# A change to a kernel

A Trainium2 kernel in Tile for eight cores. Each change is traced through the code before it is run; then its result is given, and at the end why.

## The reference

~~~python
import numpy as np
import jax
import jax.numpy as jnp
def _softmax(x, axis=-1):
    return jax.nn.softmax(x, axis=axis)
def _gelu(x):
    return jax.nn.gelu(x, approximate=True)
def _silu(x):
    return jax.nn.silu(x)
def _sigmoid(x):
    return jax.nn.sigmoid(x)
def _layernorm(x, axis=-1, eps=1e-05):
    m = jnp.mean(x, axis=axis, keepdims=True)
    v = jnp.var(x, axis=axis, keepdims=True)
    return (x - m) / jnp.sqrt(v + eps)
def _scatter_add(tgt, idx, src, axis=0):
    return tgt.at[idx].add(src)
def _segment_sum(src, seg, n):
    return jax.ops.segment_sum(src, seg, n)
kernel_name = 'mk_seq_preln_d1_jaxref_r8_7d34bc'
def setup_float32(seed: int=0):
    np.random.seed(seed)
    _w = jnp.asarray
    def _L0_attn_setup():
        import jax, jax.numpy as jnp
        import numpy as np
        key = jax.random.key(0)
        k1, k2, k3 = jax.random.split(key, 3)
        N, S, D = (8, 256, 128)
        x = jax.random.normal(k1, (N, S, D), dtype=jnp.float32)
        std = np.sqrt(2.0 / D).astype(np.float32)
        w_lhs = jax.random.normal(k2, (1, 1, D), dtype=jnp.float32) * std
        w_rhs = jax.random.normal(k3, (1, 1, D), dtype=jnp.float32) * std
        return {'x': x, 'w_lhs': w_lhs, 'w_rhs': w_rhs}
    _L0_attn_in = _L0_attn_setup()
    def _L0_ffn_setup():
        import math
        import jax, jax.numpy as jnp
        import numpy as np
        TOP_K = 2
        _GELU_C = math.sqrt(2.0 / math.pi)
        def gelu_new(x):
            return 0.5 * x * (1.0 + jnp.tanh(_GELU_C * (x + 0.044715 * x * x * x)))
        key = jax.random.key(0)
        ks = jax.random.split(key, 6)
        B, T, C, E, H = (2, 256, 128, 8, 512)
        s_in = 1.0 / math.sqrt(C)
        s_hid = 1.0 / math.sqrt(H)
        return {'x': jax.random.normal(ks[0], (B, T, C), dtype=jnp.float32), 'router_w': jax.random.normal(ks[1], (E, C), dtype=jnp.float32) * s_in, 'w_fc': jax.random.normal(ks[2], (E, C, H), dtype=jnp.float32) * s_in, 'b_fc': jax.random.normal(ks[3], (E, H), dtype=jnp.float32) * 0.02, 'w_proj': jax.random.normal(ks[4], (E, H, C), dtype=jnp.float32) * s_hid, 'b_proj': jax.random.normal(ks[5], (E, C), dtype=jnp.float32) * 0.02}
    _L0_ffn_in = _L0_ffn_setup()
    _d = {'L0_attn_x': _L0_attn_in['x'], 'L0_attn_w_lhs': _L0_attn_in['w_lhs'], 'L0_attn_w_rhs': _L0_attn_in['w_rhs'], 'L0_ffn_router_w': _L0_ffn_in['router_w'], 'L0_ffn_w_fc': _L0_ffn_in['w_fc'], 'L0_ffn_b_fc': _L0_ffn_in['b_fc'], 'L0_ffn_w_proj': _L0_ffn_in['w_proj'], 'L0_ffn_b_proj': _L0_ffn_in['b_proj']}
    _x0 = _d['L0_attn_x']
    _d['L0_attn_x'] = jax.random.normal(jax.random.fold_in(jax.random.key(0), 1), (4, 1024, 128), dtype=_x0.dtype)
    del _x0
    return _d
def reference_float32(L0_attn_x, L0_attn_w_lhs, L0_attn_w_rhs, L0_ffn_router_w, L0_ffn_w_fc, L0_ffn_b_fc, L0_ffn_w_proj, L0_ffn_b_proj):
    def _L0_attn_ref(x, w_lhs, w_rhs):
        import jax, jax.numpy as jnp
        import numpy as np
        lhs = x * w_lhs
        rhs = x * w_rhs
        scores = jnp.einsum('nsd,ntd->nst', lhs, rhs)
        attn = jax.nn.softmax(scores, axis=2)
        return jnp.einsum('nst,ntd->nsd', attn, x)
    def _L0_ffn_ref(x, router_w, w_fc, b_fc, w_proj, b_proj):
        import math
        import jax, jax.numpy as jnp
        import numpy as np
        TOP_K = 2
        _GELU_C = math.sqrt(2.0 / math.pi)
        def gelu_new(x):
            return 0.5 * x * (1.0 + jnp.tanh(_GELU_C * (x + 0.044715 * x * x * x)))
        B, T, C = x.shape
        E = router_w.shape[0]
        N = B * T
        xf = x.reshape(N, C)
        logits = xf @ router_w.T
        probs = jax.nn.softmax(logits, axis=-1)
        topk_probs, topk_idx = jax.lax.top_k(probs, TOP_K)
        topk_probs = topk_probs / jnp.sum(topk_probs, axis=-1, keepdims=True)
        combine = jnp.zeros((N, E), dtype=x.dtype).at[jnp.arange(N)[:, None], topk_idx].add(topk_probs)
        h = gelu_new(jnp.einsum('nc,ech->neh', xf, w_fc) + b_fc)
        out = jnp.einsum('neh,ehc->nec', h, w_proj) + b_proj
        y = jnp.einsum('nec,ne->nc', out, combine)
        return y.reshape(B, T, C)
    x = L0_attn_x
    x = x + _L0_attn_ref(_layernorm(x, axis=-1), L0_attn_w_lhs, L0_attn_w_rhs)
    x = x + _L0_ffn_ref(_layernorm(x, axis=-1), L0_ffn_router_w, L0_ffn_w_fc, L0_ffn_b_fc, L0_ffn_w_proj, L0_ffn_b_proj)
    return x
_drawn_inputs = setup_float32
def setup_float32(seed=0):
    import zlib
    import numpy as np
    out = dict(_drawn_inputs(seed))
    spreads = {}
    factors = {'L0_ffn_b_fc': 6.116, 'L0_ffn_b_proj': 4.093}
    for name, (base, spread) in spreads.items():
        noise = np.random.default_rng([zlib.crc32(name.encode()), seed]).standard_normal(out[name].shape)
        drawn = base * np.exp(spread * noise) if base else spread * noise
        out[name] = jnp.asarray(drawn.astype(out[name].dtype))
    for name, factor in factors.items():
        out[name] = (out[name] * factor).astype(out[name].dtype)
    return out
def setup_inputs():
    return {k: jnp.asarray(v).astype(jnp.bfloat16) for k, v in setup_float32(0).items()}
def reference(**inputs):
    out = reference_float32(**{k: v.astype(jnp.float32) for k, v in inputs.items()})
    return jax.tree.map(lambda v: v.astype(jnp.bfloat16), out)
~~~

## The kernel

This version passes the check below.

~~~python
from contextlib import ExitStack
import concourse.bass as bass
from concourse import mybir
from concourse.masks import make_identity
F32 = mybir.dt.float32
BF = mybir.dt.bfloat16
ACT = mybir.ActivationFunctionType
ALU = mybir.AluOpType
ET = mybir.EngineType
PSUM = bass.MemoryType.PSUM
AXX = mybir.AxisListType.X
def input_shard_spec():
    return {"L0_attn_x": (("core_a", "core_b"), None, None)}
def kernel(tc, ins, outs):
    nc = tc.nc
    x = ins["L0_attn_x"]
    wl, wr = ins["L0_attn_w_lhs"], ins["L0_attn_w_rhs"]
    rw = ins["L0_ffn_router_w"]
    wfc, bfc = ins["L0_ffn_w_fc"], ins["L0_ffn_b_fc"]
    wpj, bpj = ins["L0_ffn_w_proj"], ins["L0_ffn_b_proj"]
    out = outs[0]
    with tc.tile_pool(name="sb", bufs=1) as sb, tc.tile_pool(name="wk", bufs=3) as wk, \
         tc.tile_pool(name="psB", bufs=2, space=PSUM) as psB, \
         tc.tile_pool(name="psC", bufs=2, space=PSUM) as psC, \
         ExitStack() as ffn_pools, ExitStack() as attn_pools, \
         tc.manual_schedule(engines={ET.PE, ET.Activation, ET.DVE, ET.SP, ET.Pool}):
        S = lambda shape, dt, name: sb.tile(shape, dt, name=name)
        psA = attn_pools.enter_context(tc.tile_pool(name="psA", bufs=4, space=PSUM))
        warm = S([128, 512], BF, "warm")
        nc.vector.memset(warm[:], 0.0)
        pw0 = psA.tile([128, 512], F32, name="pw0", tag="a")
        def warmup(n, w=512):
            for _ in range(n):
                nc.tensor.matmul(pw0[:, 0:w], lhsT=warm[:, 0:128], rhs=warm[:, 0:w], start=True, stop=True)
        warmup(5)
        xs = S([128, 2, 384], BF, "xs")
        xs3 = S([128, 2, 128], BF, "xs3")
        xv = x.rearrange("n (h t) d -> (n h) t d", h=2)
        nc.sync.dma_start(out=xs[:], in_=xv[:, 0:384, :].rearrange("h (p j) d -> p h (j d)", j=3))
        for t in range(2):
            (nc.sync, nc.scalar)[t].dma_start(out=xs3[64 * t:64 * t + 64], in_=xv[:, 384 + t:512:2, :].rearrange("h q d -> q h d"))
        wlr = S([128, 2], BF, "wlr")
        nc.scalar.dma_start(out=wlr[:, 0:1], in_=wl.rearrange("a b d -> d (a b)"))
        nc.scalar.dma_start(out=wlr[:, 1:2], in_=wr.rearrange("a b d -> d (a b)"))
        nc.scalar.preload_act_table_set("natural_log_exp_and_others")
        w1r = S([128, 8, 512], BF, "w1r")
        w1b = S([128, 8, 512], BF, "w1b")
        w1 = S([128, 8, 512], BF, "w1")
        w2 = S([128, 8, 4, 128], BF, "w2")
        bps = S([8, 128], BF, "bps")
        wfcv = wfc.rearrange("e c h -> c e h")
        for q in range(2):
            es = slice(4 * q, 4 * q + 4)
            nc.sync.dma_start(out=w1r[:, es, :], in_=wfcv[:, es, :])
            nc.sync.dma_start(out=w1b[:, es, :], in_=wfcv[0:1, es, :].broadcast_to([128, 4, 512]))
        nc.sync.dma_start(out=w2[:], in_=wpj.rearrange("e (p j) c -> p e j c", j=4))
        nc.sync.dma_start(out=bps[:], in_=bpj[:, :])
        rws = S([8, 128], BF, "rws")
        nc.gpsimd.dma_start(out=rws[:], in_=rw[:, :])
        wrow = S([1, 2, 128], BF, "wrow")
        nc.gpsimd.dma_start(out=wrow[:, 0, :], in_=wl.rearrange("a b d -> a (b d)"))
        nc.gpsimd.dma_start(out=wrow[:, 1, :], in_=wr.rearrange("a b d -> a (b d)"))
        own = nc.vector.snap(nc.vector.partition_id() % 2)
        wprod = S([1, 128], F32, "wprod")
        wmax = S([1, 1], F32, "wmax")
        flag = S([1, 1], mybir.dt.int32, "flag")
        guard_engines = [ET.PE, ET.Activation, ET.DVE, ET.Pool, ET.SP]
        guard_regs = nc.alloc_registers("guard", engines=guard_engines)
        def guard_flag():
            nc.vector.tensor_tensor(wprod[:], wrow[:, 0, :], wrow[:, 1, :], op=ALU.mult)
            nc.vector.tensor_reduce(wmax[:], wprod[:], axis=AXX, op=ALU.max, apply_absolute_value=True)
            nc.vector.tensor_scalar(flag[:], wmax[:], 128.0, 60.0, op0=ALU.mult, op1=ALU.is_gt)
        def guard_load(*engines):
            for e in engines:
                nc.engines[e].reg_load(guard_regs[e], flag[0:1, 0:1])
        ident = S([128, 128], BF, "ident")
        make_identity(nc, ident[:])
        center = S([128, 128], BF, "center")
        nc.gpsimd.tensor_scalar(center[:], ident[:], 1.0 / 128, None, op0=ALU.subtract)
        mhalf = S([128, 8], F32, "mhalf")
        nc.gpsimd.memset(mhalf[:], -0.5)
        iot = S([128, 8], F32, "iot")
        nc.gpsimd.iota(iot[:], pattern=[[1, 8]], base=0, channel_multiplier=0, allow_small_or_imprecise_dtypes=True)
        xn = S([128, 8, 146], BF, "xn")
        nc.gpsimd.memset(xn[:, :, 128:129], 1.0)
        eps = S([128, 1], F32, "eps")
        nc.gpsimd.memset(eps[:], 1e-5)
        xn2 = S([128, 4, 128], BF, "xn2")
        nc.gpsimd.memset(xn2[:, :, 0:1], 1.0)
        wcol = S([128, 1], F32, "wcol")
        nc.gpsimd.tensor_tensor(wcol[:], wlr[:, 0:1], wlr[:, 1:2], op=ALU.mult)
        st = S([128, 8, 6], F32, "st")
        mv = S([128, 8, 2], F32, "mv")
        rstd = S([128, 8], F32, "rstd")
        kT = S([128, 8, 128], BF, "kT")
        qT = S([128, 512], BF, "qT")
        def src(k):
            half = own if k < 4 else 1 - own
            j = k % 4
            if j == 3:
                return xs3[:, bass.ds(half, 1), :].rearrange("p a d -> p (a d)")
            return xs[:, bass.ds(half, 1), 128 * j:128 * j + 128].rearrange("p a d -> p (a d)")
        def rstd_act(r, v):
            nc.scalar.activation(r, v, ACT.Ln, bias=eps[:, 0:1])
            nc.scalar.activation(r, r, ACT.Exp, scale=-0.5)
        def bn(lo, hi):
            for k in range(lo, hi):
                nc.vector.bn_stats(st[:, k, :], src(k))
        def aggr(lo, hi):
            for k in range(lo, hi):
                nc.vector.bn_aggr(mv[:, k, :], st[:, k, :])
        def norm(k):
            nc.vector.tensor_scalar(xn[:, k, 0:128], src(k), mv[:, k, 0:1], rstd[:, k:k + 1],
                                    op0=ALU.subtract, op1=ALU.mult)
        pxT = psA.tile([128, 8, 128], BF, name="pxT", tag="a")
        xT = S([128, 8, 128], BF, "xT")
        rwT = S([128, 8], BF, "rwT")
        rwf = S([128, 8], F32, "rwf")
        rwp = S([128, 2, 8], BF, "rwp")
        L0 = S([128, 4, 8], F32, "L0")
        def x_T(js):
            for h in range(2):
                for j in js:
                    nc.tensor.transpose(pxT[:, 4 * h + j, :], xs3[:, h, :] if j == 3 else xs[:, h, 128 * j:128 * j + 128], ident[:])
        def router_rows(lhs, out):
            for q in range(2):
                nc.tensor.matmul(out, lhsT=lhs, rhs=rwp[:, q, :], start=(q == 0), stop=(q == 1))
        def xn_pair(lo, hi, p):
            nc.vector.tensor_copy(xn[:, lo:hi, 129:137], p)
        def xn_pair_lo(lo, hi, p):
            nc.vector.tensor_tensor(xn[:, lo:hi, 137:145], p, xn[:, lo:hi, 129:137], op=ALU.subtract)
        x_T((0, 1, 2))
        prw = psB.tile([128, 8], BF, name="prw", tag="b")
        nc.tensor.transpose(prw[:], rws[:], ident[0:8, 0:8])
        warmup(1)
        x_T((3,))
        warmup(1)
        bn(0, 3)
        bn(4, 5)
        bn(3, 4)
        aggr(0, 4)
        rstd_act(rstd[:, 0:4], mv[:, 0:4, 1])
        nc.scalar.activation(xT[:], pxT[:], ACT.Copy)
        bn(5, 7)
        nc.vector.tensor_copy(rwT[:], prw[:])
        prc = psB.tile([128, 8], F32, name="prc", tag="b")
        nc.tensor.matmul(prc[:], lhsT=center[:], rhs=rwT[:], start=True, stop=True)
        warmup(1, 256)
        nc.scalar.activation(rwf[:], prc[:], ACT.Copy)
        nc.gpsimd.tensor_copy(rwp[:, 0, :], rwf[:])
        nc.gpsimd.tensor_tensor(rwp[:, 1, :], rwf[:], rwp[:, 0, :], op=ALU.subtract)
        pt0 = [psC.tile([128, 2, 128], BF, name=f"pt0{i}", tag="c") for i in range(2)]
        for k in range(4):
            norm(k)
            nc.tensor.transpose(pt0[k // 2][:, k % 2, :], xn[:, k, 0:128], ident[:])
            if k < 3:
                warmup(1, 128)
        warmup(2, 256)
        nc.vector.tensor_copy(kT[:, 0:2, :], pt0[0][:])
        aggr(4, 7)
        rstd_act(rstd[:, 4:7], mv[:, 4:7, 1])
        nc.vector.tensor_copy(kT[:, 2:4, :], pt0[1][:])
        pr0 = psC.tile([128, 12, 8], F32, name="pr0", tag="c")
        for k in range(4):
            router_rows(kT[:, k, :], pr0[:, k, :])
        bn(7, 8)
        nc.vector.tensor_scalar(qT[:], kT[:, 0:4, :].rearrange("p a b -> p (a b)"), wcol[:, 0:1], None, op0=ALU.mult)
        aggr(7, 8)
        rstd_act(rstd[:, 7:8], mv[:, 7:8, 1])
        ex = [S([128, 8, 256], BF, f"ex{h}") for h in range(2)]
        av01 = [psB.tile([128, 145], F32, name=f"av{h}", tag="b") for h in range(2)]
        av = {0: av01[0][:], 1: av01[1][:]}
        def scores(s, g):
            sc = psA.tile([128, 4, 128], F32, name="sc", tag="a")
            for i in range(4):
                nc.tensor.matmul(sc[:, i, :], lhsT=kT[:, 4 * g + i, :], rhs=qT[:, s * 128:(s + 1) * 128],
                                 start=True, stop=True)
            return sc
        def exps(s, g, sc):
            nc.scalar.activation(ex[s // 2][:, 4 * g:4 * g + 4, (s % 2) * 128:(s % 2) * 128 + 128], sc[:], ACT.Exp)
        def avmm(s, g):
            for t in range(4 * g, 4 * g + 4):
                nc.tensor.matmul(av[s], lhsT=ex[s // 2][:, t, (s % 2) * 128:(s % 2) * 128 + 128],
                                 rhs=xn[:, t, 0:145], start=(t == 0), stop=(t == 7))
        x1 = S([128, 4, 128], F32, "x1")
        rl = S([128, 4], F32, "rl")
        st2 = S([128, 4, 6], F32, "st2")
        mv2 = S([128, 4, 2], F32, "mv2")
        rs2 = S([128, 4], F32, "rs2")
        hT = S([128, 4, 128], BF, "hT")
        lg = S([128, 4, 8], F32, "lg")
        def recip(s):
            nc.vector.reciprocal(rl[:, s:s + 1], av[s][:, 128:129])
        def add1(s):
            nc.vector.scalar_tensor_tensor(x1[:, s, :], in0=av[s][:, 0:128], scalar=rl[:, s:s + 1],
                                           in1=src(s), op0=ALU.mult, op1=ALU.add)
        def lgA(s):
            nc.vector.scalar_tensor_tensor(lg[:, s, :], in0=av[s][:, 129:137], scalar=rl[:, s:s + 1],
                                           in1=L0[:, s, :], op0=ALU.mult, op1=ALU.add)
        def lgB(s):
            nc.vector.scalar_tensor_tensor(lg[:, s, :], in0=av[s][:, 137:145], scalar=rl[:, s:s + 1],
                                           in1=lg[:, s, :], op0=ALU.mult, op1=ALU.add)
        def bn2(s):
            nc.vector.bn_stats(st2[:, s, :], x1[:, s, :])
        def ag2(s):
            nc.vector.bn_aggr(mv2[:, s, :], st2[:, s, :])
        def rstd2(lo, hi):
            hs = slice(lo, hi)
            nc.gpsimd.tensor_scalar(rs2[:, hs], mv2[:, hs, 1], 1e-5, None, op0=ALU.add)
            nc.gpsimd.tensor_tensor(rs2[:, hs], rs2[:, hs], mhalf[:, hs], op=ALU.pow)
        def ln2(eng, lo, hi):
            for s in range(lo, hi):
                eng.tensor_scalar(xn2[:, s, 1:128], x1[:, s, 1:128], mv2[:, s, 0:1], rs2[:, s:s + 1],
                                        op0=ALU.subtract, op1=ALU.mult)
        def ln2T(lo, hi):
            pt = psB.tile([128, hi - lo, 128], BF, name="pt2", tag="b")
            for s in range(lo, hi):
                nc.tensor.transpose(pt[:, s - lo, :], xn2[:, s, :], ident[:])
            return pt
        def ln2Tc(lo, hi, pt):
            nc.vector.tensor_copy(hT[:, lo:hi, :], pt[:])
        top = S([128, 4, 8], F32, "top")
        tix = S([128, 4, 8], mybir.dt.uint32, "tix")
        tif = S([128, 4, 2], F32, "tif")
        dl = S([128, 4, 1], F32, "dl")
        th = S([128, 4, 1], F32, "th")
        w12 = S([128, 4, 2], F32, "w12")
        r1 = S([128, 4, 8], F32, "r1")
        r2 = S([128, 4, 8], F32, "r2")
        hsum = S([128, 4, 8], F32, "hsum")
        hdif = S([128, 4, 8], F32, "hdif")
        cmb = S([128, 4, 8], F32, "cmb")
        acc = S([128, 4, 128], F32, "acc")
        xb = S([128, 4, 128], F32, "xb")
        cmbb = S([128, 4, 8], BF, "cmbb")
        cT = S([8, 4, 128], BF, "cT")
        def router_max(lo, hi):
            for s in range(lo, hi):
                nc.vector.max(top[:, s, :], lg[:, s, :])
        def router_idx(lo, hi):
            hs = slice(lo, hi)
            for s in range(lo, hi):
                nc.vector.max_index(tix[:, s, :], top[:, s, :], lg[:, s, :])
            nc.vector.tensor_tensor(dl[:, hs, 0], top[:, hs, 0], top[:, hs, 1], op=ALU.subtract)
        def router_if(lo, hi):
            nc.vector.tensor_copy(tif[:, lo:hi, :], tix[:, lo:hi, 0:2])
        def router_dl(lo, hi):
            nc.vector.tensor_tensor(dl[:, lo:hi, 0], dl[:, lo:hi, 0], rs2[:, lo:hi], op=ALU.mult)
        def router_th(lo, hi):
            nc.scalar.activation(th[:, lo:hi, :], dl[:, lo:hi, :], ACT.Tanh, scale=0.5)
        def router_m1(s):
            for q, r in ((0, r1), (1, r2)):
                nc.vector.tensor_scalar(r[:, s, :], iot[:], tif[:, s, q:q + 1], 0.5, op0=ALU.is_equal, op1=ALU.mult)
            nc.vector.tensor_tensor(hsum[:, s, :], r1[:, s, :], r2[:, s, :], op=ALU.add)
            nc.vector.tensor_tensor(hdif[:, s, :], r1[:, s, :], r2[:, s, :], op=ALU.subtract)
        def router_c1(s):
            nc.vector.scalar_tensor_tensor(cmb[:, s, :], in0=hdif[:, s, :], scalar=th[:, s, :], in1=hsum[:, s, :],
                                           op0=ALU.mult, op1=ALU.add)
        def router_m(lo, hi):
            hs = slice(lo, hi)
            n = hi - lo
            for q, r in ((0, r1), (1, r2)):
                nc.vector.tensor_tensor(r[:, hs, :], iot[:].rearrange("p (a e) -> p a e", a=1).broadcast_to([128, n, 8]),
                                        tif[:, hs, q:q + 1].broadcast_to([128, n, 8]), op=ALU.is_equal)
        def router_c(lo, hi, eng=nc.vector):
            hs = slice(lo, hi)
            n = hi - lo
            for q, sg in ((0, 0.5), (1, -0.5)):
                eng.tensor_scalar(w12[:, hs, q:q + 1], th[:, hs, :], sg, 0.5, op0=ALU.mult, op1=ALU.add)
            for q, r in ((0, r1), (1, r2)):
                eng.tensor_tensor(r[:, hs, :], r[:, hs, :], w12[:, hs, q:q + 1].broadcast_to([128, n, 8]), op=ALU.mult)
            eng.tensor_tensor(cmb[:, hs, :], r1[:, hs, :], r2[:, hs, :], op=ALU.add)
        def comb_T(lo, hi, eng=nc.vector):
            pct = psC.tile([8, hi - lo, 128], BF, name="pct", tag="c")
            for s in range(lo, hi):
                nc.tensor.transpose(pct[:, s - lo, :], cmbb[:, s, :], ident[:])
            eng.tensor_copy(cT[:, lo:hi, :], pct[:])
        def bias2(lo, hi, eng=nc.vector):
            pbp = psC.tile([128, hi - lo, 128], F32, name="pbp", tag="c")
            for s in range(lo, hi):
                nc.tensor.matmul(pbp[:, s - lo, :], lhsT=cT[:, s, :], rhs=bps[:], start=True, stop=True)
            for s in (2, 0):
                eng.tensor_tensor(xb[:, s:s + 2, :], pbp[:, s:s + 2, :], x1[:, s:s + 2, :], op=ALU.add)
        def fold(eng, lo, hi):
            for e in range(lo, hi):
                eng.tensor_tensor(w1[:, e, :], w1r[:, e, :], w1b[:, e, :], op=ALU.subtract)
        def fold_bias(lo, hi):
            nc.sync.dma_start(out=w1[0:1, lo:hi, :], in_=bfc[lo:hi, :].rearrange("(a e) h -> a e h", a=1))
        fold(nc.gpsimd, 2, 4)
        fold_bias(2, 4)
        sc0 = [scores(k, 0) for k in range(4)]
        for k in range(4):
            exps(k, 0, sc0[k])
        for k in range(4, 8):
            norm(k)
        xn_pair(0, 4, pr0[:, 0:4, :])
        pt1 = psC.tile([128, 4, 128], BF, name="pt1", tag="c")
        for k in range(4, 8):
            nc.tensor.transpose(pt1[:, k - 4, :], xn[:, k, 0:128], ident[:])
        xn_pair_lo(0, 4, pr0[:, 0:4, :])
        for k in range(8):
            router_rows(xT[:, k, :], pr0[:, 4 + k, :])
        nc.vector.tensor_copy(kT[:, 4:8, :], pt1[:])
        fold(nc.vector, 0, 1)
        nc.vector.tensor_copy(L0[:].rearrange("p (a k) e -> p a k e", a=1),
                              pr0[:, 4:12, :].rearrange("p (h k) e -> p h k e", h=2)[:, bass.ds(own, 1)])
        sc1 = [scores(k, 1) for k in range(2)]
        pr1 = psC.tile([128, 4, 8], F32, name="pr1", tag="c")
        for k in range(4):
            router_rows(kT[:, 4 + k, :], pr1[:, k, :])
        avmm(0, 0)
        fold(nc.vector, 1, 2)
        fold_bias(0, 2)
        xn_pair(4, 8, pr1[:])
        xn_pair_lo(4, 8, pr1[:])
        fold(nc.vector, 6, 7)
        exps(0, 1, sc1[0])
        sc1.append(scores(2, 1))
        exps(1, 1, sc1[1])
        avmm(0, 1)
        exps(2, 1, sc1[2])
        sc1.append(scores(3, 1))
        exps(3, 1, sc1[3])
        fold(nc.gpsimd, 4, 6)
        fold_bias(4, 6)
        fold(nc.gpsimd, 7, 8)
        fold_bias(6, 8)
        avmm(1, 0)
        avmm(1, 1)
        av23 = psC.tile([128, 2, 145], F32, name="av23", tag="c")
        for s in (2, 3):
            av[s] = av23[:, s - 2, :]
        y0 = S([128, 128], F32, "y0")
        epl = S([128, 1], F32, "epl")
        nc.vector.scalar_tensor_tensor(y0[:], in0=src(0), scalar=av[0][:, 128:129], in1=av[0][:, 0:128],
                                       op0=ALU.mult, op1=ALU.add)
        nc.vector.tensor_scalar(epl[:], av[0][:, 128:129], av[0][:, 128:129], 1e-5, op0=ALU.mult, op1=ALU.mult)
        recip(0)
        nc.vector.bn_stats(st2[:, 0, :], y0[:])
        nc.vector.scalar_tensor_tensor(lg[:, 0, :], in0=L0[:, 0, :], scalar=av[0][:, 128:129],
                                       in1=av[0][:, 129:137], op0=ALU.mult, op1=ALU.add)
        ag2(0)
        nc.scalar.activation(rs2[:, 0:1], mv2[:, 0:1, 1], ACT.Ln, bias=epl[:, 0:1])
        nc.scalar.activation(rs2[:, 0:1], rs2[:, 0:1], ACT.Exp, scale=-0.5)
        nc.scalar.preload_act_table(ACT.Gelu_apprx_tanh)
        nc.vector.tensor_tensor(lg[:, 0, :], lg[:, 0, :], av[0][:, 137:145], op=ALU.add)
        recip(1)
        add1(1)
        router_max(0, 1)
        avmm(2, 0)
        avmm(2, 1)
        avmm(3, 0)
        avmm(3, 1)
        nc.vector.tensor_scalar(xn2[:, 0, 1:128], y0[:, 1:128], mv2[:, 0, 0:1], rs2[:, 0:1], op0=ALU.subtract, op1=ALU.mult)
        pt0_ = ln2T(0, 1)
        bn2(1)
        ln2Tc(0, 1, pt0_)
        ag2(1)
        lgA(1)
        router_idx(0, 1)
        rstd2(1, 2)
        ln2(nc.gpsimd, 1, 2)
        nc.gpsimd.tensor_scalar(x1[:, 0, :], y0[:], rl[:, 0:1], None, op0=ALU.mult)
        lgB(1)
        router_dl(0, 1)
        router_if(0, 1)
        nc.vector.reciprocal(rl[:, 2:4], av23[:, :, 128])
        router_m1(0)
        add1(2)
        add1(3)
        hb = {}
        attn_pools.close()
        psP = ffn_pools.enter_context(tc.tile_pool(name="psP", bufs=4, space=PSUM, reuse_waits="tile"))
        def ffn1(s, e):
            p1 = psP.tile([128, 4, 128], F32, name="p1", tag="p")
            hh = wk.tile([128, 4, 128], BF, name="hh", bufs=6)
            hb[s, e] = hh
            for j in range(4):
                nc.tensor.matmul(p1[:, j, :], lhsT=w1[:, e, j:512:4], rhs=hT[:, s, :], start=True, stop=True)
            nc.scalar.activation(hh[:], p1[:], ACT.Gelu_apprx_tanh)
        def ffn2(s, e, dst, pool):
            hh = hb.pop((s, e))
            p2 = pool.tile([128, 128], F32, name="p2", tag="b" if pool is psB else "c")
            for j in range(4):
                nc.tensor.matmul(p2[:], lhsT=hh[:, j, :], rhs=w2[:, e, j, :], start=(j == 0), stop=(j == 3))
            if e == 0 and s < 2:
                nc.vector.tensor_scalar(acc[:, s, :], p2[:], cmb[:, s, e:e + 1], None, op0=ALU.mult)
            else:
                nc.vector.scalar_tensor_tensor(dst if e == 7 and s > 1 else acc[:, s, :], in0=p2[:],
                                               scalar=cmb[:, s, e:e + 1], in1=(xb if e == 0 else acc)[:, s, :],
                                               op0=ALU.mult, op1=ALU.add)
        def finish(s, dst, eng=nc.vector):
            eng.tensor_tensor(dst, acc[:, s, :], xb[:, s, :], op=ALU.add)
        ov = out.rearrange("n (h t) d -> (n h) t d", h=2)
        ov012 = ov[:, 0:384, :].rearrange("r (p j) d -> p r (j d)", j=3)
        mine = [S([128, n * 128], BF, f"mine{c}") for c, n in enumerate((2, 1, 1))]
        every = [S([128, 8, 256], BF, "every0"), S([128, 8, 128], BF, "every1"), S([64, 8, 2, 128], BF, "every2")]
        final = [mine[0][:, 0:128], mine[0][:, 128:256], mine[1][:], mine[2][:]]
        with tc.collective(replica_groups=[list(range(8))], shared_outs=[e[:] for e in every], sems=3) as cc:
            def exchange(c):
                if c < 2:
                    cc.remote_dma_broadcast_einops(every[c][:], mine[c][:], remote_sem=cc.sems[c], repeat="R p f -> S p R f")
                else:
                    cc.remote_dma_broadcast_einops(every[c][:], mine[c][:], remote_sem=cc.sems[c],
                                                   repeat="R (t q) f -> S q R t f", sizes={"t": 2})
            def store(c):
                cc.wait_inc(cc.sems[c], 16, acquire=[every[c][:]])
                if c < 2:
                    nc.sync.dma_start(out=ov012[:, :, 256 * c:256 * c + 256 - 128 * c], in_=every[c][:])
                else:
                    nc.sync.dma_start(out=ov[:, 384:512, :].rearrange("r (q t) d -> q r (t d)", t=2),
                                      in_=every[c].rearrange("q r t d -> q r (t d)"))
            steps = [(s, e) for s in range(4) for e in range(8)]
            issued = 0
            late = []
            def ahead(n):
                nonlocal issued
                while issued < min(n, len(steps)):
                    ffn1(*steps[issued])
                    issued += 1
            ahead(1)
            router_th(0, 1)
            router_c1(0)
            ahead(4)
            nc.vector.tensor_tensor(lg[:, 2:4, :], av23[:, :, 129:137], rl[:, 2:4].rearrange("p (s a) -> p s a", a=1).broadcast_to([128, 2, 8]), op=ALU.mult)
            bn2(2)
            nc.vector.tensor_tensor(r1[:, 2:4, :], av23[:, :, 137:145], rl[:, 2:4].rearrange("p (s a) -> p s a", a=1).broadcast_to([128, 2, 8]), op=ALU.mult)
            for i, (s, e) in enumerate(steps):
                ahead(i + (4 if i < 24 else 3))
                ffn2(s, e, final[s], psC if i % 2 else psB)
                if i == 0:
                    nc.vector.tensor_tensor(lg[:, 2:4, :], lg[:, 2:4, :], L0[:, 2:4, :], op=ALU.add)
                    bn2(3)
                    ag2(2)
                    nc.vector.tensor_tensor(lg[:, 2:4, :], lg[:, 2:4, :], r1[:, 2:4, :], op=ALU.add)
                    ag2(3)
                    rstd2(2, 4)
                if i == 1:
                    router_max(1, 4)
                if i == 2:
                    pt1_ = ln2T(1, 2)
                    ln2Tc(1, 2, pt1_)
                    router_idx(1, 4)
                if i == 3:
                    router_if(1, 4)
                    router_dl(1, 4)
                    ln2(nc.gpsimd, 2, 3)
                if i == 4:
                    router_m(1, 4)
                    router_th(1, 4)
                    router_c(1, 4, nc.gpsimd)
                    nc.gpsimd.tensor_copy(cmbb[:], cmb[:])
                    ln2(nc.gpsimd, 3, 4)
                if i == 8:
                    comb_T(0, 4)
                if i == 9:
                    pt2_ = ln2T(2, 4)
                    ln2Tc(2, 4, pt2_)
                if i == 11:
                    bias2(0, 4)
                if i in (7, 15):
                    late.append(s)
                if i == 15:
                    for k in late:
                        finish(k, final[k], nc.gpsimd)
                    exchange(0)
                    store(0)
                if i == 20:
                    guard_flag()
                if i == 23:
                    exchange(1)
                    store(1)
                    guard_load(ET.Pool, ET.SP)
                if i == 31:
                    exchange(2)
                    store(2)
        guard_load(ET.PE, ET.Activation, ET.DVE)
        def stable():
            nc.scalar.preload_act_table_set("natural_log_exp_and_others")
            mx = S([128, 4], F32, "mx")
            er = S([128, 1024], BF, "er")
            for s in range(4):
                rows = [psP.tile([128, 512], F32, name="row", tag="p") for _ in range(2)]
                for g in range(2):
                    nc.tensor.matmul(rows[g][:], lhsT=qT[:, s * 128:(s + 1) * 128],
                                     rhs=kT[:, 4 * g:4 * g + 4, :].rearrange("p a b -> p (a b)"), start=True, stop=True)
                    nc.vector.tensor_reduce(mx[:, g:g + 1], rows[g][:], axis=AXX, op=ALU.max)
                nc.vector.tensor_tensor(mx[:, 2:3], mx[:, 0:1], mx[:, 1:2], op=ALU.max)
                nc.vector.tensor_scalar(mx[:, 3:4], mx[:, 2:3], -1.0, None, op0=ALU.mult)
                for g in range(2):
                    nc.scalar.activation(er[:, 512 * g:512 * g + 512], rows[g][:], ACT.Exp, bias=mx[:, 3:4])
                for g in range(2):
                    pe_ = psC.tile([128, 4, 128], BF, name="pe_", tag="c")
                    for i in range(4):
                        t = 4 * g + i
                        nc.tensor.transpose(pe_[:, i, :], er[:, t * 128:(t + 1) * 128], ident[:])
                    nc.vector.tensor_copy(ex[s // 2][:, 4 * g:4 * g + 4, (s % 2) * 128:(s % 2) * 128 + 128], pe_[:])
                avs = psB.tile([128, 145], F32, name="avs", tag="b")
                av[s] = avs[:]
                avmm(s, 0)
                avmm(s, 1)
                recip(s)
                add1(s)
                lgA(s)
                bn2(s)
                lgB(s)
                ag2(s)
            rstd_act(rs2[:], mv2[:, :, 1])
            nc.scalar.preload_act_table(ACT.Gelu_apprx_tanh)
            ln2(nc.vector, 0, 4)
            ln2Tc(0, 4, ln2T(0, 4))
            router_max(0, 4)
            router_idx(0, 4)
            router_if(0, 4)
            router_dl(0, 4)
            router_m(0, 4)
            router_th(0, 4)
            router_c(0, 4)
            nc.vector.tensor_copy(cmbb[:], cmb[:])
            comb_T(0, 4)
            bias2(0, 4)
            mine_s = S([128, 4, 128], BF, "mine_s")
            every_s = S([128, 8, 512], BF, "every_s")
            with tc.collective(replica_groups=[list(range(8))], shared_outs=[every_s[:]], sems=1) as cs:
                for s in range(4):
                    for e in range(8):
                        ffn1(s, e)
                        ffn2(s, e, mine_s[:, s, :], psB)
                    if s < 2:
                        finish(s, mine_s[:, s, :])
                cs.remote_dma_broadcast_einops(every_s[:], mine_s.rearrange("p a b -> p (a b)"),
                                               remote_sem=cs.sems[0], repeat="R p f -> S p R f")
                cs.wait_inc(cs.sems[0], 16, acquire=[every_s[:]])
                nc.sync.dma_start(out=ov012, in_=every_s[:, :, 0:384])
                for t in range(2):
                    nc.sync.dma_start(out=ov[:, 384 + t:512:2, :].rearrange("r q d -> q r d"),
                                      in_=every_s[64 * t:64 * t + 64, :, 384:512])
        unsafe = bass.RuntimeValue.of_register_unchecked(guard_regs, min_val=0, max_val=1)
        with tc.If(unsafe != 0, preferred_fallthrough_block=False):
            stable()
~~~

## The check

Each version is built for the chip and then run in the instruction-level simulator with its race detector on. The run must end, and the outputs must be finite and agree with the reference within bounds. A version can fail by a data race, a semaphore race, a deadlock, NaN or inf, wrong values, a read of memory that it has not written, or a refusal by the build. The simulator fills memory that was never written with NaN and refuses most reads of bytes that still belong to an earlier tile. Tile gives a tile its slot at its first write; tiles of one tag take their slots in the order in which the code first writes them, while other ready work may be reordered; a deadlock over slots is found when the kernel is built.

## Change 1, to the kernel above

~~~diff
--- before.py
+++ after.py
@@ -402,7 +402,7 @@
                     cc.remote_dma_broadcast_einops(every[c][:], mine[c][:], remote_sem=cc.sems[c], repeat="R p f -> S p R f")
                 else:
                     cc.remote_dma_broadcast_einops(every[c][:], mine[c][:], remote_sem=cc.sems[c],
-                                                   repeat="R (t q) f -> S q R t f", sizes={"t": 2})
+                                                   repeat="R (q t) f -> S q R t f", sizes={"t": 2})
             def store(c):
                 cc.wait_inc(cc.sems[c], 16, acquire=[every[c][:]])
                 if c < 2:
~~~

### Trace

1. The diff has one hunk, in `exchange`, the `else` branch that runs only for `c == 2`. The pattern `"R (t q) f -> S q R t f"` becomes `"R (q t) f -> S q R t f"`, with `sizes={"t": 2}` kept. It touches the source `mine[2]` ([128, 128] BF), the destination `every[2]` ([64, 8, 2, 128] BF) and `cc.sems[2]`. No tile, pool tag, PSUM bank or wait constant is edited.

2. Shapes. Does the new pattern still fit? The source partition axis is 128, so t = 2 gives q = 64 under both spellings. The destination axes are q = 64, R = 8, t = 2, f = 128, which is `every[2]` exactly. The bytes are equal too: 128 rows of 256 B per sending core, all landing once, so every element of `every[2]` still has one writer. Uninitialised data closes on that bijection.

3. Which token sits on which partition of `mine[2]`? `final[3]` is `mine[2][:]`, written by `ffn2(3, 7, ...)` from `acc[:, 3, :]`. Partitions are kept through `xb`, `x1[:, 3, :]` and `src(3)`. `src(3)` reads `xs3`, which is loaded by `out=xs3[64 * t:64 * t + 64], in_=xv[:, 384 + t:512:2, :]`. So partition p = 64t + q holds token 384 + 2q + t. Checks: p = 0 holds 384, p = 1 holds 386, p = 63 holds 510, p = 64 holds 385, p = 127 holds 511.

4. Could an intermediate step re-order the partitions? Queries come from `norm(3)` and a transpose with `ident`, so column p of `qT[:, 384:512]` is partition p. `avmm(3, g)` then puts that query back on partition p. `hT[:, 3, :]` and `ffn2` do the same through `lhsT=hh[:, j, :]`. The order of step 3 therefore stands at `mine[2]`.

5. Before the change, `every[2][q, r, t]` = `mine[2]` of core r at partition 64t + q, which is token 384 + 2q + t. `store(2)` writes to `ov[:, 384:512, :].rearrange("r (q t) d -> q r (t d)", t=2)`, so slot (q, t) goes to token 384 + 2q + t. The two agree, which explains why source and store are spelled differently.

6. After the change, slot (q, t) receives partition p = 2q + t. First trip, q = 0: t = 0 gives p = 0, token 384, stored at 384; t = 1 gives p = 1, token 386, stored at 385. Middle, q = 32, t = 0: p = 64 holds token 385, stored at 448. Last, q = 63: t = 0 gives p = 126, holding 509, stored at 510; t = 1 gives p = 127, token 511, stored at 511. A row is right only where 2(p mod 64) + p div 64 = p, that is p = 0 and p = 127. So 126 of 128 rows in each of the eight halves are misplaced, nearly a quarter of the output.

7. Does a later write repair them? `store(0)` and `store(1)` cover tokens 0 to 383 only. `stable()` would rewrite everything, but it runs only if `flag` is set, which needs max |wl·wr| · 128 > 60, or a product above 0.469. The weights have std sqrt(2/128) = 0.125, so the product of the two unit normals would have to pass 30. The branch is not taken for such draws, so the wrong rows stay.

8. Synchronisation: `cc.wait_inc(cc.sems[c], 16, acquire=[every[c][:]])` still precedes the store, and the final `nc.sync.dma_start` still reads `every[2]` after it. How the broadcast splits its source into descriptors or adds up increments is not printed. Both spellings need t to reach other partitions on the source side: step 64 before, step 1 now, with q stepping 2. The Trainium skill's DMA page warns that later dims stepping partitions mis-address; if a builder splits by t, then for each t the new source is 64 partitions at step 2 in dim 0. The skill's one-row rule for dim 0 concerns compute engines, so it does not forbid this DMA. A refusal of the stride by the unseen helper stays possible, but no printed line shows it.

9. Size of the error: each misplaced row carries another token's residual, a unit normal row plus its layers. The values are finite, and they differ from the reference by order one across most of those rows. No bound meant for bf16 rounding admits that.

10. Weighing: the permutation of step 6 is certain on every schedule once the transfer builds. A build refusal of the strided source comes next, only as a possibility. Races, NaN and unwritten reads have no support. The forecast is finite wrong values in tokens 385 to 510 of each half.

Verdict before the run: it gives wrong values (chance of passing: 2 in 100).

### Result

The version gave wrong values.

~~~text
AssertionError: relative error 6.986055e-01 > 2e-2
assert 0.6986054579846362 < 0.02
~~~

## Trying a fix

Step 6 found this fault: 126 of 128 rows misplaced in a quarter of the output give about sqrt(2 · 126/512) = 0.70, against the reported 0.6986. The repair puts token 384 + p on partition p at the xs3 load and mends the matching store in stable().

~~~diff
--- before.py
+++ after.py
@@ -39,5 +39,5 @@
         nc.sync.dma_start(out=xs[:], in_=xv[:, 0:384, :].rearrange("h (p j) d -> p h (j d)", j=3))
         for t in range(2):
-            (nc.sync, nc.scalar)[t].dma_start(out=xs3[64 * t:64 * t + 64], in_=xv[:, 384 + t:512:2, :].rearrange("h q d -> q h d"))
+            (nc.sync, nc.scalar)[t].dma_start(out=xs3[64 * t:64 * t + 64], in_=xv[:, 384 + 64 * t:448 + 64 * t, :].rearrange("h q d -> q h d"))
         wlr = S([128, 2], BF, "wlr")
         nc.scalar.dma_start(out=wlr[:, 0:1], in_=wl.rearrange("a b d -> d (a b)"))
@@ -534,5 +534,5 @@
                 nc.sync.dma_start(out=ov012, in_=every_s[:, :, 0:384])
                 for t in range(2):
-                    nc.sync.dma_start(out=ov[:, 384 + t:512:2, :].rearrange("r q d -> q r d"),
+                    nc.sync.dma_start(out=ov[:, 384 + 64 * t:448 + 64 * t, :].rearrange("r q d -> q r d"),
                                       in_=every_s[64 * t:64 * t + 64, :, 384:512])
         unsafe = bass.RuntimeValue.of_register_unchecked(guard_regs, min_val=0, max_val=1)
~~~

Partition 2q + t now holds token 384 + 2q + t, which the edited pattern puts in slot (q, t), and store(2) writes that slot to the same token. Attention sums over keys, so their new common order changes only rounding. Tile shapes, DMA counts and waits stay. The remaining risk is a misread source stride of the broadcast; the size of the error speaks for a plain permutation. The branch stable() is not expected to run, so its store rests on reading. Chance of passing: 93 in 100.

The patched version passed the check.

The run confirms that the new load order, the kept pattern and `store(2)` agree; the patched version was not run on a chip. The patch cures the fault and keeps the changed pattern. The guard of step 7 is not expected to fire on these weights, so the edited store in `stable()` rests on reading. It is needed there, since `mine_s` keeps the partition order of `xs3`.

## Why change 1 failed

The rule is that the load into `xs3`, the grouping in `exchange(2)` and the view in `store(2)` must compose to the identity on tokens; it comes from the kernel's own layout. Before the change, the load's `384 + t:512:2` was paired with the (t q) grouping, and that pairing protected these lines. A chip running the same mapping would write the same wrong rows, so it would be harmed too; no chip run is given.

The trace in hindsight. The forecast was right. Step 6 decided it, and it holds on a recount: partitions 0 and 127 are the only fixed points, and 126 of 512 is 24.6 percent of the rows. The guard figure of step 7 also holds: 60/128 = 0.469, divided by 0.125 squared, is 30.

Step 8 left open whether the build would refuse the strided source. Both the failing run and the patched version, which keeps the new pattern, show that it does not. The order that step 8 claims is held by `acquire=[every[c][:]]`: the wait itself executes nothing, and this core's later accesses to that buffer wait for the count.

To carry over. When a rearrange pattern on an exchange changes, follow a general index from the load's partition layout through the exchange to the store's view; the first and last partitions alone do not suffice, since here both stay in place. Matching shapes, byte counts and semaphore counts do not show that the grouping order matches.
